# A change to a kernel

A Trainium2 kernel in raw Bass. Each change is traced through the code before it is run; then its result is given, and at the end why.

## The inputs

The reference program's inputs, by name, type and shape:

~~~text
x: float32 [8, 128, 512]
ctx_4096: float32 [8, 128, 512]
mask_BxSxS2_ff1: float32 [8, 128, 128]
mask_BxSxS2_bk0: bool [8, 128, 128]
L0_xattn_wq: float32 [512, 4096]
L0_xattn_wk: float32 [512, 1024]
L0_xattn_wv: float32 [512, 1024]
L0_xattn_wo: float32 [4096, 512]
L0_ffn_w12: float32 [1024, 512]
L0_ffn_b12: float32 [1024]
L0_ffn_w3: float32 [512, 512]
L0_ffn_b3: float32 [512]
L1_xattn_position_bias: float32 [32, 128, 128]
L1_xattn_ln_weight: float32 [512]
L1_xattn_w_q: float32 [4096, 512]
L1_xattn_w_k: float32 [4096, 512]
L1_xattn_w_v: float32 [4096, 512]
L1_xattn_w_out: float32 [512, 4096]
L1_ffn_Wq: float32 [64, 512]
L1_ffn_Wr: float32 [48, 64]
L1_ffn_aux_keys: float32 [128, 64]
L1_ffn_aux_values: float32 [128, 512]
L1_ffn_Wvd: float32 [32, 512]
L1_ffn_Wvu: float32 [512, 32]
L1_ffn_Wu1: float32 [128, 512]
L1_ffn_bu1: float32 [128]
L1_ffn_Wu2: float32 [1, 128]
L1_ffn_bu2: float32 [1]
L1_ffn_gate_w1: float32 []
L1_ffn_gate_bias: float32 []
L1_ffn_log_rel: float32 [128]
~~~

## The kernel

This version passes the check below. Parts that the changes do not touch are left out, as marked.

~~~python
import concourse.bass as bass
from concourse import mybir
from contextlib import ExitStack
F32 = mybir.dt.float32
F32R = mybir.dt.float32r
ALU = mybir.AluOpType
ACT = mybir.ActivationFunctionType
AX = mybir.AxisListType
B = 8
S = 128
D = 512
C = D // 128
T = B * S
HALF = 512
HD = 128
EPS = 1e-5
EXP_MAX = 80.0
MASKED = -1e30
SLOTS = 128
BOT = 64
RDIM = 48
VB = 32
ITEM = 1024
class Layer:
    def __init__(self, name, iters, heads, shared_kv, ring_base, soft_base, item_base, slots):
        self.name, self.iters, self.heads, self.shared_kv = name, iters, heads, shared_kv
        self.rope = shared_kv
        self.v_cols = HD if shared_kv else heads * HD
        self.v_units = B * self.v_cols // HALF
        self.first = [("K", 0, 0), ("K", 0, 1), ("Q", 0, 0), ("Q", 0, 1)]
        self.ring_base = ring_base
        self.items = ["O0", "QA", "KV", "QB", "O1"] if shared_kv else ["QA", "O0", "KV", "QB"]
        self.early = ["KV", "QA", "QB"] if shared_kv else ["QA", "QB", "KV"]
        self.units = [e for j in range(heads) for e in self.steps(j, False) if e[0] in ("K", "Q", "V", "O", "PV")]
        self.high = [e for e in self.units if e[0] != "O" and not (shared_kv and e[0] == "V")]
        self.loop_ring = ring_base + len(self.first)
        self.ring_end = self.loop_ring + len(self.units) * iters - len(self.first)
        self.soft_base = soft_base
        self.soft_end = soft_base + 2 * heads * iters
        self.slots = slots
        self.item_base = item_base
        self.loop_item = item_base + len(self.early)
        self.item_end = self.loop_item + len(self.items) * iters - len(self.early)
    def steps(self, j, last):
        k, q = [("K", j + 1, u) for u in range(2)], [("Q", j + 1, u) for u in range(2)]
        k_next, q_next = ([], []) if last else (self.first[:2], self.first[2:])
        v = [("V", 0, n) for n in range(self.v_units)]
        w = [("W", 0, n) for n in range(2)]
        s = [("S", j, 0), ("S", j, 1), ("N", j, 0), ("N", j, 1)]
        t = [("T", j, u) for u in range(2)]
        pv = [[("PV", h, u) for u in range(2)] for h in range(self.heads)]
        o = [[("O", p, b) for b in range(B)] for p in range(self.heads // 2)]
        item = {n: [] if last and n[0] != "O" else [("I", n, 0)] for n in self.items}
        if self.shared_kv:
            a = [("A", n, 0) for n in (k_next + q_next if j == 3 else q)]
            if j == 0:
                return item["O0"] + s + v[:1] + q[:1] + w[:1] + q[1:] + a + v[1:] + t
            if j == 1:
                return item["QA"] + s + q[:1] + w[1:] + q[1:] + a + pv[0] + t
            if j == 2:
                return item["KV"] + s + q + a + pv[1] + t
            return (item["QB"] + s + o[0] + item["O1"] + pv[2] + t + k_next + a[:1] + q_next[:1] + a[1:2] + pv[3]
                    + a[2:3] + q_next[1:] + o[1][:2] + a[3:] + o[1][2:])
        c = [] if last and j == 1 else [("C", 1 - j, u) for u in range(2)]
        if j == 0:
            return s + c + v[:2] + t + item["QA"] + v[2:] + k + item["O0"] + q + pv[0]
        return s + c + k_next + t + item["KV"] + q_next[:1] + pv[1] + q_next[1:] + item["QB"] + o[0]
    def ring(self, i, unit, back=0):
        k = self.units.index(unit)
        if isinstance(i, int) and i == self.iters - 1:
            k -= len([n for n in self.units[:k] if n in self.first])
        return (i - back) * len(self.units) + (self.loop_ring + k + 1)
    def bank(self, unit, i=0):
        k = self.units.index(unit)
        return (self.loop_ring + k) % 4
    def soft(self, i, j, u):
        return i * (2 * self.heads) + (self.soft_base + 2 * j + u + 1)
    def item(self, i, name, back=0):
        at = self.items.index(name)
        if isinstance(i, int) and i == self.iters - 1:
            at = [n for n in self.items if n[0] == "O"].index(name)
        return (i - back) * len(self.items) + (self.loop_item + at + 1)
L0 = Layer("L0", 8, 4, True, 0, 0, 0, [2, 0, 1, 2, 0])
FFN_ITEMS = ["F0", "F1", "W3a", "W3b", "F2", "F3"]
FFN_ITEM = L0.item_end
FFN_RING = L0.ring_end
FFN_J = 4
X_UNITS = [(f"X{n}", j, u) for j in range(FFN_J) for u in range(2) for n in (1, 2)]
Y_RING = FFN_RING + len(X_UNITS)
L1 = Layer("L1", 16, 2, False, Y_RING + B, L0.soft_end, FFN_ITEM + len(FFN_ITEMS), [1, 0, 1, 0])
TAIL_ITEM = L1.item_end
TAIL_RING = L1.ring_end
ITEMS = TAIL_ITEM + 1
assert FFN_RING % 4 == 0 and L1.ring_base % 4 == 0 and len(L0.units) % 4 == 0 and len(L1.units) % 4 == 0
def slot_plan():
    slot = [0, 1, 0] + L0.slots * (L0.iters - 1) + [2, 1]
    slot += [0, 1] * (len(FFN_ITEMS) // 2)
    slot += [0, 1, 0] + L1.slots * (L1.iters - 1) + [1]
    return slot + [0]
SLOT = slot_plan()
def loads(n):
    return sum(1 for s in SLOT[:n + 1] if s == SLOT[n])
assert len(SLOT) == ITEMS and all(SLOT[n] != SLOT[n - 1] for n in range(1, ITEMS))
ROPE_ITER = len([n for n in L0.units if n[0] in "KQ"])
ROPE_ALL = len([n for n in L0.units if n[0] in "KQ"]) * L0.iters
LN_VE = [2 * B + 1, 2 * (2 * B + 2) - 1, 3 * (2 * B + 2) - 1, 4 * (2 * B + 2) - 1 + 4 + B]
LN_MS = LN_VE[2] + 4
TAIL_STEPS = (["vd", "gmat", "rk", "var1", "query0", "query1", "rq0", "rq1", "v0", "sq0", "poly0", "cubic0", "inner0",
# ... lines 109 to 113 left out
TD = {name: n + 1 for n, name in enumerate(TAIL_STEPS)}
OUT_READY = len(TAIL_STEPS)
def xattn_ffn_kernel(nc, x, ctx_t, stream, mask0, mask1, cos_sin, ident_in, position_bias, ln_weight, b12, b3,
                     tail_wvd, tail_auxv, tail_wvu, tail_keys, tail_wr, tail_logrel, tail_cols, tail_scalars, out):
    es = ExitStack()
    with es:
        def sb(name, shape, dt=F32):
            return es.enter_context(nc.sbuf_tensor(name, shape, dt))
        def sem(name):
            return es.enter_context(nc.semaphore(name))
        cT = [sb(f"cT_{p}", [128, C, T], F32R) for p in ("hi", "lo")]
        xT = [sb(f"xT_{p}", [128, C, T], F32R) for p in ("hi", "lo")]
        VO = [sb(f"VO_{p}", [128, 4 * T], F32R) for p in ("hi", "lo")]
        OT = [v[:, 2 * T:4 * T].rearrange("p (h t) -> p h t", h=2) for v in VO]
        GT = [v[:, :].rearrange("p (j t) -> p j t", j=4) for v in VO]
        W = {n: [sb(f"w{n}_{p}", [128, ITEM], F32R) for p in ("hi", "lo")] for n in ("QA", "QB", "KV", "O")}
        QT = [sb(f"QT_{p}", [128, T], F32R) for p in ("hi", "lo")]
        KT = [sb(f"KT_{p}", [128, T], F32R) for p in ("hi", "lo")]
        PT = [sb(f"PT_{p}", [128, 2, HALF], F32R) for p in ("hi", "lo")]
# ... lines 133 to 136 left out
        rot = sb("rot", [128, 2, HALF])
        prod = sb("prod", [128, 2, HALF])
        table = sb("table", [128, 2, HD])
        comb = rot
        vtmp = sb("vtmp", [128, HALF])
        ctx_raw = [t[:].rearrange("p a n -> p (a n)") for t in (rot, prod, probs)] + [raw[2][:]]
        lnw = sb("lnw", [128, D])
        ident = sb("ident", [128, 128])
# ... lines 145 to 169 left out
        query = neg[:].rearrange("p b s -> p (b s)")
        rq = prod[:].rearrange("p a s -> p (a s)")
        allones = sb("allones", [128, 128])
        ring = [es.enter_context(nc.psum_tensor(f"ring{n}", [128, HALF], F32)) for n in range(4)]
        score = [es.enter_context(nc.psum_tensor(f"score{n}", [128, HALF], F32)) for n in range(2)]
        turned = [es.enter_context(nc.psum_tensor(f"turned{n}", [128, HALF], F32)) for n in range(2)]
# ... lines 176 to 184 left out
        rope_sum = sem("rope_sum")
        rope_hi = sem("rope_hi")
        rope_ready = sem("rope_ready")
        s_filled = sem("s_filled")
        masked_ready = sem("masked_ready")
# ... lines 190 to 224 left out
        out_done = sem("out_done")
        def both(pair, fn):
            return [fn(t) for t in pair]
        PARTS = ((0, 0), (0, 1), (1, 0))
        def weights_of(layer, kind, j):
            if layer.shared_kv:
                name, half = ("KV", "KV".index(kind)) if kind in "KV" else (("QA", "QB")[j // 2], j % 2)
            else:
                name, half = ("QA", "QB")[j], 0 if kind == "Q" else 1
            return [w[:, half * HALF:(half + 1) * HALF].rearrange("p (c d) -> p c d", c=C) for w in W[name]]
        def item_of(layer, kind, j):
            if layer.shared_kv:
                return "KV" if kind in "KV" else ("QA", "QB")[j // 2]
            return ("QA", "QB")[j]
        def values(layer, part):
            return VO[part][:, 0:B * layer.v_cols].rearrange("p (b n) -> p b n", b=B)
        def destination(layer, unit):
            kind, j, u = unit
            if kind == "Q":
                return both(QT, lambda t: t[:, u * HALF:(u + 1) * HALF])
            if kind == "K":
                return both(KT, lambda t: t[:, u * HALF:(u + 1) * HALF])
            if kind == "V":
                return both(VO, lambda t: t[:, u * HALF:(u + 1) * HALF])
            return both(OT, lambda t: t[:, j % 2, u * HALF:(u + 1) * HALF])
        def rope_count(layer, i, unit):
            order = [n for n in layer.units if n[0] in "KQ"]
            if i is None:
                return layer.first.index(unit) + 1
            return i * len(order) + (len(layer.first) + order.index(unit) + 1)
        def hi_count(layer, i, unit):
            order = layer.high
            base = 0 if layer is L0 else HI_L1
            if i is None:
                return base + layer.first.index(unit) + 1
            k = order.index(unit)
            if isinstance(i, int) and i == layer.iters - 1:
                k -= len([n for n in order[:k] if n in layer.first])
            return i * len(order) + (base + len(layer.first) + k + 1)
        HI_L1 = len(L0.high) * L0.iters
        def ring_count(layer, i, unit):
            return layer.ring_base + layer.first.index(unit) + 1 if i is None else layer.ring(i, unit)
        def ring_bank(layer, i, unit):
            if i is None:
                return (layer.ring_base + layer.first.index(unit)) % 4
            if isinstance(i, int):
                return (layer.ring(i, unit) - 1) % 4
            return layer.bank(unit)
        def is_rope(layer, unit):
            return layer.rope and unit[0] in "KQ"
        DEST = {"KV": "KV", "QA": "QA", "QB": "QB", "O0": "O", "O1": "O"}
        def freed_by(layer, i, name):
            if name == "KV":
                return layer.ring(i, ("V", 0, layer.v_units - 1))
            if layer.shared_kv:
                if name == "QA":
                    return layer.ring(i, ("Q", 1, 1))
                if name == "QB":
                    return layer.ring(i, ("Q", 3, 1))
                if name == "O1":
                    return layer.ring(i, ("O", 0, B - 1))
                return layer.ring(i, ("O", 1, B - 1), back=1) if not isinstance(i, int) else layer.ring(i - 1, ("O", 1, B - 1))
            if name == "QA":
                return i * len(layer.units) + layer.loop_ring
            if name == "QB":
                return layer.ring(i, ("Q", 1, 1))
            return layer.ring(i, ("O", 0, B - 1), back=1) if not isinstance(i, int) else layer.ring(i - 1, ("O", 0, B - 1))
        def item_plan(layer, i, last, name):
            n = layer.item(i, name)
            if isinstance(n, int):
                return n, SLOT[n - 1], 16 * loads(n - 1)
            k = layer.items.index(name)
            slot = layer.slots[k]
            each = layer.slots.count(slot)
            return n, slot, i * (16 * each) + 16 * loads(layer.loop_item + k)
        def loop(eng, layer, body):
            with eng.Fori(0, layer.iters - 1) as i:
                body(i, False)
            body(layer.iters - 1, True)
        block = es.enter_context(nc.Block())
        @block.sync
        def _(sp):
            def load(n):
                if n >= 2:
                    sp.wait_ge(w_ready, n - 1)
                sp.dma_start(raw[SLOT[n]][:], stream[n * 128:(n + 1) * 128, :]).then_inc(raw_in[SLOT[n]], 16)
            def layer_loads(layer):
                for n in range(layer.item_base + 2 * (layer is L0), layer.loop_item):
                    load(n)
                def body(i, last):
                    for name in layer.items:
                        if last and name[0] != "O":
                            continue
                        if not layer.shared_kv and name == "QA":
                            sp.wait_ge(comb_ready, i * 4 + 2)
                            sp.dma_start(table[:, 0, :], position_bias[bass.ds(i * (2 * S) + 2 * S, S), :]).then_inc(bias_in[0], 16)
                        if not layer.shared_kv and name == "KV":
                            sp.wait_ge(comb_ready, i * 4 + 4)
                            sp.dma_start(table[:, 1, :], position_bias[bass.ds(i * (2 * S) + 3 * S, S), :]).then_inc(bias_in[1], 16)
# ... lines 324 to 346 left out
        def _(act):
# ... lines 348 to 357 left out
            def high(dest, n, slot, count):
                act.wait_ge(raw_in[slot], count)
                act.activation(dest, raw[slot][:], ACT.Copy).then_inc(w_hi, 1)
            def normed(stage):
                act.wait_ge(ln_step, LN_VE[stage])
                act.activation(sd[:], ve[:], ACT.Sqrt).then_inc(ln_sqrt, 1)
                if stage == 2:
                    act.wait_ge(ln_step, LN_MS)
                    act.activation(msq[:], msq[:], ACT.Sqrt).then_inc(ln_sqrt, 1)
                for b in range(B):
                    act.wait_ge(y_turned, stage * B + b + 1)
                    act.activation(xT[0][:, :, b * S:(b + 1) * S],
                                   turned[b % 2][:].rearrange("p (c t) -> p c t", c=C), ACT.Copy).then_inc(y_hi, 1)
            def evacuate(layer, i, unit):
                act.wait_ge(ring_filled, ring_count(layer, i, unit))
                bank = ring[ring_bank(layer, i, unit)]
                if is_rope(layer, unit):
                    n = rope_count(layer, i, unit)
                    if not isinstance(n, int) or n > 2:
                        act.wait_ge(rope_sum, n - 2)
                    buf = rot[:, unit[2], :]
                    act.activation(buf[0:64, :], bank[64:128, :], ACT.Copy)
                    act.activation(buf[64:128, :], bank[0:64, :], ACT.Copy).then_inc(hi_done, 1)
                else:
                    act.activation(destination(layer, unit)[0], bank[:], ACT.Copy).then_inc(hi_done, 1)
            def exponentials(layer, i, j, u):
                act.wait_ge(max_ready, layer.soft(i, j, u))
                for t in range(4):
                    p = probs[:, u, t * S:(t + 1) * S]
                    ins = act.activation(p, p, ACT.Exp, bias=nmax[:, u, t:t + 1], accum_out=ssum[:, u, t:t + 1])
                ins.then_inc(exp_done, 1)
            def values_high(layer, i, n):
                act.wait_ge(v_turned, i * 2 + n + 1)
                act.activation(VO[0][:, n * HALF:(n + 1) * HALF], turned[n][:], ACT.Copy).then_inc(v_hi, 1)
            def turned_high(layer, i, j, u):
                act.wait_ge(t_filled, layer.soft(i, j, u))
                act.activation(PT[0][:, u, :], turned[u][:], ACT.Copy).then_inc(pt_hi, 1)
            def attention(layer):
                free = {"KV": Y_RING + B, "QA": FFN_RING + 12, "QB": FFN_RING + 16}
                for k, name in enumerate(layer.early):
# ... lines 398 to 401 left out
                    if layer is L0 and name == "KV":
                        for c in range(1, C):
                            context_high(c)
                for unit in layer.first[:2]:
                    evacuate(layer, None, unit)
                normed(0 if layer is L0 else 2)
                for unit in layer.first[2:]:
                    evacuate(layer, None, unit)
                def item(i, last, name):
                    n, slot, count = item_plan(layer, i, last, name)
                    act.wait_ge(ring_filled, freed_by(layer, i, name))
                    high(W[DEST[name]][0][:], n, slot, count)
                def body(i, last):
                    for j in range(layer.heads):
                        for unit in layer.steps(j, last):
# ... lines 417 to 422 left out
                            elif unit[0] == "I":
                                item(i, last, unit[1])
                            elif unit in layer.high:
                                evacuate(layer, i, unit)
                loop(act, layer, body)
            def context_high(c):
                act.wait_ge(ctx_in[c], 16)
                act.activation(cT[0][:, c, :], ctx_raw[c], ACT.Copy).then_inc(ctx_hi, 1)
# ... lines 431 to 435 left out
            def ffn_item(name):
                n = FFN_ITEM + FFN_ITEMS.index(name)
                act.wait_ge(ring_filled, free[name])
                high(W[dest[name]][0][:], n + 1, SLOT[n], 16 * loads(n))
# ... lines 440 to 442 left out
            for j in range(FFN_J):
                for u in range(2):
# ... lines 445 to 447 left out
                    act.wait_ge(ring_freed, FFN_RING + 2 * k + 2)
                    act.activation(GT[0][:, j, u * HALF:(u + 1) * HALF], prod[:, u, :], ACT.Copy).then_inc(g_hi, 1)
                    if u == 0 and j in (1, 2):
                        ffn_item(("F2", "F3")[j - 1])
            act.wait_ge(x_plus, B)
            act.dma_start(lnw[:], ln_weight.partition_broadcast(128)).then_inc(row_in, 16)
            act.dma_start(raw[2][:, 0:B * S // 4].bitcast(mybir.dt.uint8).rearrange("p (b k) -> p b k", b=B),
                          mask1.rearrange("b q k -> q b k")).then_inc(mask_in, 16)
            act.wait_ge(rope_ready, ROPE_ALL)
            act.dma_start(table[:, 0, :], position_bias[0:S, :]).then_inc(bias_in[0], 16)
            act.dma_start(table[:, 1, :], position_bias[S:2 * S, :]).then_inc(bias_in[1], 16)
# ... lines 459 to 479 left out
        def _(pe):
            def ring_wait(n):
                if isinstance(n, int) and n <= 4:
                    return
                pe.wait_ge(ring_freed, n - 4)
            def project(layer, i, unit):
# ... lines 486 to 490 left out
                for c in range(C):
                    if layer is L0 and i is None and unit == layer.first[0]:
                        pe.wait_ge(ctx_ready, c + 1)
                    for k, (a, b) in enumerate(PARTS):
# ... lines 495 to 510 left out
            def output(layer, i, unit):
                _, pair, b = unit
                n = ring_count(layer, i, unit)
                ring_wait(n)
                bank = ring[ring_bank(layer, i, unit)]
                for h in range(2):
                    for k, (a, e) in enumerate(PARTS):
                        mm = pe.matmul(bank[:], OT[a][:, h, b * S:(b + 1) * S], W["O"][e][:, h * D:(h + 1) * D],
                                       start=(h == 0 and k == 0), stop=(h == 1 and k == 2))
                mm.then_inc(ring_filled, 1)
            def scores(layer, i, j, u):
                unit = ("Q", j, u)
                if layer.rope and j > 0:
                    pe.wait_ge(rope_ready, rope_count(layer, i, unit))
                elif layer.rope:
                    pe.wait_ge(rope_ready, i * ROPE_ITER + (len(layer.first) - 1 + u))
                elif j > 0:
                    pe.wait_ge(ring_freed, ring_count(layer, i, unit))
                else:
                    pe.wait_ge(ring_freed, i * len(layer.units) + (layer.loop_ring + layer.units.index(unit) + 1 - len(layer.units)))
                for t in range(4):
                    at = (4 * u + t) * S
# ... lines 533 to 536 left out
            def turn_values(layer, i, n):
                pe.wait_ge(ring_freed, layer.ring(i, ("V", 0, n)))
                if n == 1:
                    pe.wait_ge(pt_ready, layer.soft(i, 0, n))
                for t in range(4):
                    mm = pe.transpose(turned[n][:, t * S:(t + 1) * S], vtmp[:, t * S:(t + 1) * S], ident[:])
                mm.then_inc(v_turned, 1)
            def turn_probs(layer, i, j, u):
                pe.wait_ge(p_ready, layer.soft(i, j, u))
                if layer is L0 and j == 0 and u == 0:
                    pe.wait_ge(v_ready, i * 2 + 1)
                for t in range(4):
                    mm = pe.transpose(turned[u][:, t * S:(t + 1) * S], probs[:, u, t * S:(t + 1) * S], ident[:])
                mm.then_inc(t_filled, 1)
            def attend(layer, i, j, u):
                head = 0 if layer.shared_kv else j
                v = [values(layer, p) for p in range(2)]
                unit = ("PV", j, u)
                ring_wait(ring_count(layer, i, unit))
                pe.wait_ge(pt_ready, layer.soft(i, j, u))
                if j == 0 and layer.shared_kv:
                    pe.wait_ge(v_ready, i * 2 + u + 1)
                elif j == 0:
                    pe.wait_ge(ring_freed, layer.ring(i, ("V", 0, (u + 1) * layer.v_units // 2 - 1)))
                bank = ring[ring_bank(layer, i, unit)]
# ... lines 562 to 566 left out
                mm.then_inc(ring_filled, 1)
            def outputs(layer, i, pair, b):
                if b == 0:
                    pe.wait_ge(w_ready, layer.item(i, f"O{pair}"))
                if b % 4 == 0:
                    pe.wait_ge(ring_freed, ring_count(layer, i, ("PV", 2 * pair + 1, b // 4)))
                output(layer, i, ("O", pair, b))
            def turn_rows(stage):
                for b in range(B):
                    pe.wait_ge(y_ready, stage * B + b + 1)
                    if stage * B + b >= 2:
                        pe.wait_ge(y_lo, stage * B + b - 1)
                    src = probs[:, b % 2, :]
                    for c in range(C):
                        mm = pe.transpose(turned[b % 2][:, c * 128:(c + 1) * 128], src[:, c * 128:(c + 1) * 128], ident[:])
                    mm.then_inc(y_turned, 1)
            def attention(layer):
                stage = 0 if layer is L0 else 2
                pe.wait_ge(w_ready, layer.item_base + layer.early.index(item_of(layer, "K", 0)) + 1)
                for unit in layer.first[:2]:
                    project(layer, None, unit)
                turn_rows(stage)
                pe.wait_ge(w_ready, layer.item_base + layer.early.index("QA") + 1)
                for unit in layer.first[2:]:
                    pe.wait_ge(y_lo, stage * B + 4 * (unit[2] + 1))
                    project(layer, None, unit)
                pe.wait_ge(w_ready, layer.loop_item)
                if layer is L1:
                    pe.wait_ge(ring_freed, layer.loop_ring)
                def weights_wait(i, unit):
                    kind, j, _ = unit
                    if kind != "V" and j == 0:
                        pe.wait_ge(w_ready, layer.item(i, item_of(layer, kind, 0)))
                    else:
                        name = "KV" if kind == "V" else item_of(layer, kind, j)
                        pe.wait_ge(w_ready, i * len(layer.items) + (layer.loop_item - len(layer.items) + layer.items.index(name) + 1))
                def body(i, last):
                    for j in range(layer.heads):
                        for unit in layer.steps(j, last):
                            if unit in layer.units and unit[0] in "KQV" and unit[2] == 0:
                                weights_wait(i, unit)
                            if unit[0] == "S":
                                scores(layer, i, *unit[1:])
                            elif unit[0] == "T":
                                turn_probs(layer, i, *unit[1:])
                            elif unit[0] == "PV":
                                attend(layer, i, *unit[1:])
                            elif unit[0] == "O":
                                outputs(layer, i, *unit[1:])
                            elif unit[0] == "W":
                                turn_values(layer, i, unit[2])
                            elif unit[0] == "V" and not layer.shared_kv:
                                project_values(layer, i, unit)
                            elif unit in layer.units:
                                project(layer, i, unit)
                loop(pe, layer, body)
# ... lines 623 to 703 left out
        def _(dve):
# ... lines 705 to 707 left out
            def step():
                Steps.n += 1
                return Steps.n
            def stats_of(b, added=None):
                if added is not None:
                    dve.wait_ge(ring_freed, added)
                dve.bn_stats(stats[:, b, :], xs[:, b, :]).then_inc(ln_step, 1)
                step()
            def means():
                for b in range(B):
                    if b == 0:
                        dve.wait_ge(ln_step, Steps.n)
                    dve.bn_aggr(mv[:, b, :], stats[:, b, :]).then_inc(ln_step, 1)
                    step()
            def lower(stage, b):
                dve.wait_ge(y_hi, stage * B + b + 1)
                dst = slice(b * S, (b + 1) * S)
                dve.tensor_tensor(xT[1][:, :, dst], turned[b % 2][:].rearrange("p (c t) -> p c t", c=C),
                                  xT[0][:, :, dst].bitcast(F32), ALU.subtract).then_inc(y_lo, 1)
            def normed(stage):
                means()
                dve.wait_ge(ln_step, Steps.n)
                dve.tensor_scalar(ve[:], mv[:, :, 1], EPS, None, ALU.add).then_inc(ln_step, 1)
                assert step() == LN_VE[stage], (stage, Steps.n)
                dve.wait_ge(ln_sqrt, stage + 1 + (stage == 3))
# ... lines 733 to 739 left out
                if stage == 2:
                    dve.tensor_scalar(msq[:], msq[:], EPS, None, ALU.add).then_inc(ln_step, 1)
                    assert step() == LN_MS, Steps.n
                    dve.wait_ge(ln_sqrt, stage + 2)
# ... lines 744 to 746 left out
                for b in range(B):
# ... lines 748 to 752 left out
                    if stage != 2:
                        dve.tensor_scalar(y, xs[:, b, :], mv[:, b, 0:1], rstd[:, b:b + 1], ALU.subtract, ALU.mult).then_inc(y_ready, 1)
                    else:
                        if b >= 2:
                            dve.wait_ge(x_plus, B + b - 1)
                        y2 = prod[:, b % 2, :]
                        dve.tensor_scalar(y2, xs[:, b, :], mv[:, b, 0:1], rstd[:, b:b + 1], ALU.subtract, ALU.mult).then_inc(ln_step, 1)
                        dve.wait_ge(ln_step, step())
                        dve.scalar_tensor_tensor(y, y2, rrms[:, b:b + 1], lnw[:], ALU.mult, ALU.mult).then_inc(y_ready, 1)
                    if b >= 1:
                        lower(stage, b - 1)
                lower(stage, B - 1)
            def lows(layer, i, unit):
                hi, lo = destination(layer, unit)
                dve.wait_ge(hi_done, hi_count(layer, i, unit))
                dve.tensor_tensor(lo, ring[ring_bank(layer, i, unit)][:], hi.bitcast(F32), ALU.subtract).then_inc(ring_freed, 1)
            def rope_cos(layer, i, unit):
                n = rope_count(layer, i, unit)
                dve.wait_ge(hi_done, hi_count(layer, i, unit))
                if not isinstance(n, int) or n > 2:
                    dve.wait_ge(rope_ready, n - 2)
                dve.tensor_tensor(prod[:, unit[2], :].rearrange("p (b t) -> p b t", b=4),
                                  ring[ring_bank(layer, i, unit)][:].rearrange("p (b t) -> p b t", b=4),
                                  table[:, 0:1, :].to_broadcast([128, 4, HD]), ALU.mult).then_inc(ring_freed, 1)
            def rope_add(layer, i, unit):
                n = rope_count(layer, i, unit)
                dve.wait_ge(rope_sin, n)
                dve.wait_ge(ring_freed, ring_count(layer, i, unit))
                p = prod[:, unit[2], :]
                dve.tensor_tensor(p, p, rot[:, unit[2], :], ALU.add).then_inc(rope_sum, 1)
                dve.wait_ge(rope_sum, n)
                dve.tensor_copy(destination(layer, unit)[0], p).then_inc(rope_hi, 1)
            def evacuate(layer, i, units):
                for k, unit in enumerate(units):
                    if not is_rope(layer, unit):
                        lows(layer, i, unit)
                        continue
                    rope_cos(layer, i, unit)
                    if k >= 1:
                        rope_add(layer, i, units[k - 1])
                if is_rope(layer, units[-1]):
                    rope_add(layer, i, units[-1])
            def mask_and_max(layer, i, j, u):
                dve.wait_ge(s_filled, layer.soft(i, j, u))
                if layer is L1:
                    dve.wait_ge(comb_ready, i * 4 + 2 * j + u + 1)
                p4 = probs[:, u, :].rearrange("p (b k) -> p b k", b=4)
                s4 = score[u][:].rearrange("p (b k) -> p b k", b=4)
                add = neg[:, 4 * u:4 * u + 4, :] if layer is L0 else comb[:, u, :].rearrange("p (b k) -> p b k", b=4)
                dve.tensor_tensor(p4, s4, add, ALU.add).then_inc(masked_ready, 1)
                dve.wait_ge(masked_ready, layer.soft(i, j, u))
                dve.tensor_reduce(nmax[:, u, :], p4, AX.X, ALU.max, negate=True).then_inc(max_ready, 1)
            def inverse_sum(layer, i, j, u):
                dve.wait_ge(exp_done, layer.soft(i, j, u))
                if layer is L0:
                    dve.reciprocal(rsum[:, u, :], ssum[:, u, :]).then_inc(rsum_ready, 1)
                else:
                    dve.reciprocal(sinv[:, u, :], ssum[:, u, :]).then_inc(inv_ready, 1)
                    dve.wait_ge(inv_ready, i * 4 + 2 * j + u + 1)
                    dve.scalar_tensor_tensor(rsum[:, u, :], nmax[:, u, :], -0.5 * MASKED, sinv[:, u, :],
                                             ALU.is_lt, ALU.mult).then_inc(rsum_ready, 1)
            def add_output(layer, i, unit):
                b = unit[2]
                dve.wait_ge(ring_filled, ring_count(layer, i, unit))
                dve.tensor_tensor(xs[:, b, :], ring[ring_bank(layer, i, unit)][:], xs[:, b, :], ALU.add).then_inc(ring_freed, 1)
            def values_low(layer, i, n):
                cols = slice(n * HALF, (n + 1) * HALF)
                dve.wait_ge(v_hi, i * 2 + n + 1)
                dve.tensor_tensor(VO[1][:, cols], turned[n][:], VO[0][:, cols].bitcast(F32), ALU.subtract).then_inc(v_ready, 1)
            def turned_low(layer, i, j, u):
                dve.wait_ge(pt_hi, layer.soft(i, j, u))
                dve.tensor_tensor(PT[1][:, u, :], turned[u][:], PT[0][:, u, :].bitcast(F32), ALU.subtract).then_inc(pt_ready, 1)
            def attention(layer):
                evacuate(layer, None, layer.first[:2])
                if layer is L0:
                    dve.wait_ge(x_in, 16)
                    for b in range(B):
                        stats_of(b)
                    normed(0)
                    dve.wait_ge(mask_in, 16)
                    dve.tensor_scalar(neg[:], neg[:], 0.0, MASKED, ALU.is_equal, ALU.mult).then_inc(neg_ready, 1)
                    dve.wait_ge(neg_ready, 2)
                else:
                    normed(2)
                evacuate(layer, None, layer.first[2:])
                if layer is L1:
                    dve.wait_ge(x_plus, 2 * B)
                def body(i, last):
                    for j in range(layer.heads):
                        for unit in layer.steps(j, last):
                            if unit[0] == "S":
                                mask_and_max(layer, i, *unit[1:])
                            elif unit[0] == "N":
                                inverse_sum(layer, i, *unit[1:])
                            elif unit[0] == "T":
                                turned_low(layer, i, *unit[1:])
                            elif unit[0] == "O":
                                add_output(layer, i, unit)
                                if last and unit[1] == layer.heads // 2 - 1 and unit[2] >= 1:
                                    stats_of(unit[2] - 1, ring_count(layer, i, unit) - 1)
                            elif unit[0] == "W":
                                values_low(layer, i, unit[2])
                            elif unit[0] == "A":
                                rope_add(layer, i, unit[1])
                            elif unit not in layer.units:
                                pass
                            elif unit[0] == "V" and layer.shared_kv:
                                dve.wait_ge(ring_filled, ring_count(layer, i, unit))
                                dve.tensor_copy(vtmp[:], ring[ring_bank(layer, i, unit)][:]).then_inc(ring_freed, 1)
                            elif is_rope(layer, unit):
                                rope_cos(layer, i, unit)
                            else:
                                lows(layer, i, unit)
                loop(dve, layer, body)
            for c in range(C):
                dve.wait_ge(ctx_hi, c + 1)
                dve.tensor_tensor(cT[1][:, c, :], ctx_raw[c], cT[0][:, c, :].bitcast(F32), ALU.subtract).then_inc(ctx_ready, 1)
            dve.wait_ge(small_in, 48)
            dve.wait_ge(ctx_ready, C)
            attention(L0)
            stats_of(B - 1, L0.ring_end)
            normed(1)
            def bounded(k):
                dve.wait_ge(ring_filled, FFN_RING + 2 * k + 1)
                dve.tensor_scalar(rot[:, k % 2, :], ring[(FFN_RING + 2 * k) % 4][:], bcol[:, k // 2:k // 2 + 1], -EXP_MAX,
                                  ALU.add, ALU.max).then_inc(g_pre, 1)
            bounded(0)
            for j in range(FFN_J):
                for u in range(2):
# ... lines 882 to 885 left out
                    dve.wait_ge(gate_exp, k + 1)
                    dve.tensor_scalar(r, r, 1.0, None, ALU.add).then_inc(g_step, 1)
                    dve.wait_ge(g_step, 2 * k + 1)
                    dve.reciprocal(r, r).then_inc(g_step, 1)
# ... lines 890 to 893 left out
                    if k >= 2:
                        dve.wait_ge(g_lo, k - 1)
                    dve.scalar_tensor_tensor(prod[:, u, :], ring[(FFN_RING + 2 * k + 1) % 4][:], bcol[:, FFN_J + j:FFN_J + j + 1], r,
                                             ALU.add, ALU.mult).then_inc(ring_freed, 1)
                    dve.wait_ge(g_hi, k + 1)
                    cols = slice(u * HALF, (u + 1) * HALF)
                    dve.tensor_tensor(GT[1][:, j, cols], prod[:, u, :], GT[0][:, j, cols].bitcast(F32), ALU.subtract).then_inc(g_lo, 1)
            dve.wait_ge(x_plus, B)
            for b in range(B):
# ... lines 903 to 912 left out
            def mark(name):
                names.append(name)
                assert name not in TD or TD[name] == len(names), (name, len(names))
                return len(names)
            stats_of(B - 1, TAIL_RING)
# ... lines 918 to 926 left out
            normed(3)
            dve.tensor_scalar(col[:, 0, :], msq[:], 1.0, None, ALU.add).then_inc(tail_dve, 1)
            mark("var1")
            def gelu_inner(u):
                dve.wait_ge(tail_pe, 6 + u)
                v, w = probs[:, u, :], rot[:, u, :]
                dve.tensor_scalar(v, ring[1 + u][:], tcols[:, 0:1], None, ALU.add).then_inc(tail_dve, 1)
                dve.wait_ge(tail_dve, mark(f"v{u}"))
                dve.tensor_tensor(w, v, v, ALU.mult).then_inc(tail_dve, 1)
# ... lines 936 to 939 left out
                dve.wait_ge(tail_dve, mark(f"cubic{u}"))
                dve.tensor_scalar(w, w, -0.5 * EXP_MAX, None, ALU.max).then_inc(tail_dve, 1)
                mark(f"inner{u}")
            def gelu(u):
                v, w = probs[:, u, :], rot[:, u, :]
                dve.wait_ge(tail_act, 2 + u)
                dve.tensor_scalar(w, w, 1.0, None, ALU.add).then_inc(tail_dve, 1)
                dve.wait_ge(tail_dve, mark(f"e1{u}"))
                dve.reciprocal(w, w).then_inc(tail_dve, 1)
                dve.wait_ge(tail_dve, mark(f"sig{u}"))
                dve.tensor_tensor(w, w, v, ALU.mult).then_inc(tail_dve, 1)
                mark(f"gelu{u}")
# ... lines 952 to 1004 left out
            dve.wait_ge(tail_act, 4 + B)
            dve.tensor_scalar(col[:, 4, :], col[:, 4, :], 1.0, None, ALU.add).then_inc(tail_dve, 1)
            dve.wait_ge(tail_dve, mark("l1"))
            dve.reciprocal(col[:, 4, :], col[:, 4, :]).then_inc(tail_dve, 1)
# ... lines 1009 to 1012 left out
            dve.wait_ge(tail_dve, mark("l4"))
            dve.tensor_scalar(col[:, 6, :], col[:, 6, :], 0.5, 1.0 / 1.5, ALU.subtract, ALU.mult).then_inc(tail_dve, 1)
            dve.wait_ge(tail_dve, mark("l5"))
            dve.tensor_scalar(col[:, 6, :], col[:, 6, :], 0.0, 1.0, ALU.max, ALU.min).then_inc(tail_dve, 1)
            dve.wait_ge(tail_dve, mark("l6"))
            dve.tensor_scalar(col[:, 7, :], col[:, 6, :], tsc[:, 0:1], tsc[:, 1:2], ALU.mult, ALU.add).then_inc(tail_dve, 1)
            dve.wait_ge(tail_dve, mark("l7"))
            dve.tensor_scalar(col[:, 7, :], col[:, 7, :], -EXP_MAX, None, ALU.max).then_inc(tail_dve, 1)
            mark("gate_in")
            dve.wait_ge(tail_act, 5 + B)
            dve.tensor_scalar(col[:, 8, :], col[:, 8, :], 1.0, None, ALU.add).then_inc(tail_dve, 1)
            dve.wait_ge(tail_dve, mark("g1"))
            dve.reciprocal(col[:, 8, :], col[:, 8, :]).then_inc(tail_dve, 1)
            dve.wait_ge(tail_dve, mark("g2"))
            dve.scalar_tensor_tensor(col[:, 9, :], col[:, 8, :], 0.05, col[:, 8, :], ALU.is_ge, ALU.mult).then_inc(tail_dve, 1)
            dve.wait_ge(tail_act, 5 + B)
            dve.reciprocal(col[:, 0, :], col[:, 11, :]).then_inc(tail_dve, 1)
            mark("gate")
            dve.wait_ge(tail_dve, mark("isum"))
            dve.tensor_tensor(col[:, 0, :], col[:, 0, :], col[:, 9, :], ALU.mult).then_inc(tail_dve, 1)
            dve.wait_ge(tail_dve, mark("scale"))
            for u in range(2):
                dve.tensor_tensor(A3[:, 4 * u:4 * u + 4, :], A3[:, 4 * u:4 * u + 4, :],
                                  col[:, 0, 4 * u:4 * u + 4].rearrange("p (b a) -> p b a", a=1).to_broadcast([128, 4, SLOTS]),
                                  ALU.mult).then_inc(tail_dve, 1)
                mark(("weights0", "weights")[u])
            for u in range(2):
                dve.wait_ge(tail_pe, 16 + u)
                dve.tensor_copy(rot[:, u, :], score[u][:]).then_inc(tail_dve, 1)
                mark(("wT0", "wT")[u])
            assert len(names) == OUT_READY, len(names)
            for b in range(B):
                dve.wait_ge(tail_pe, 18 + b)
                if b == 0:
                    dve.wait_ge(x_plus, 3 * B)
                dve.tensor_tensor(xs[:, b, :], ring[b % 4][:], xs[:, b, :], ALU.add).then_inc(tail_dve, 1)
        @block.gpsimd
        def _(pool):
            def low(dest_hi, dest_lo, n, slot):
                pool.wait_ge(w_hi, n)
                pool.tensor_tensor(dest_lo, raw[slot][:], dest_hi.bitcast(F32), ALU.subtract).then_inc(w_ready, 1)
            def rope_sin_of(layer, i, unit):
                pool.wait_ge(hi_done, hi_count(layer, i, unit))
                r = rot[:, unit[2], :].rearrange("p (b t) -> p b t", b=4)
                pool.tensor_tensor(r, r, table[:, 1:2, :].to_broadcast([128, 4, HD]), ALU.mult).then_inc(rope_sin, 1)
            def rope_low(layer, i, unit):
                hi, lo = destination(layer, unit)
                pool.wait_ge(rope_hi, rope_count(layer, i, unit))
                pool.tensor_tensor(lo, prod[:, unit[2], :], hi.bitcast(F32), ALU.subtract).then_inc(rope_ready, 1)
            def normalise(layer, i, j, u):
                p = probs[:, u, :].rearrange("p (b k) -> p b k", b=4)
                pool.wait_ge(rsum_ready, layer.soft(i, j, u))
                pool.tensor_tensor(p, p, rsum[:, u, :].rearrange("p (b a) -> p b a", a=1).to_broadcast([128, 4, S]),
                                   ALU.mult).then_inc(p_ready, 1)
            def combine(i, j, u, count):
                h = table[:, j:j + 1, :].to_broadcast([128, 4, S])
                if u == 0:
                    pool.wait_ge(bias_in[j], i * 16 + 16)
                if count is not None:
                    pool.wait_ge(masked_ready, count)
                pool.tensor_tensor(comb[:, u, :].rearrange("p (b k) -> p b k", b=4), neg[:, 4 * u:4 * u + 4, :], h,
                                   ALU.add).then_inc(comb_ready, 1)
            def attention(layer):
                for k, name in enumerate(layer.early):
                    n = layer.item_base + k
                    low(W[name][0][:], W[name][1][:], n + 1, SLOT[n])
                if layer is L0:
                    units = layer.first
                    for pair in (units[:2], units[2:]):
                        for k in range(3):
                            if k < 2:
                                rope_sin_of(layer, None, pair[k])
                            if k >= 1:
                                rope_low(layer, None, pair[k - 1])
                else:
                    for b in range(B):
                        pool.wait_ge(y_ready, 2 * B + b + 1)
                        pool.tensor_tensor(xs[:, b, :], xs[:, b, :], prod[:, b % 2, :], ALU.add).then_inc(x_plus, 1)
                    pool.wait_ge(neg_ready, 3)
                    combine(0, 0, 0, None)
                    combine(0, 0, 1, None)
                def item(i, last, name):
                    n, slot, _ = item_plan(layer, i, last, name)
                    d = W[DEST[name]]
                    low(d[0][:], d[1][:], n, slot)
                def body(i, last):
                    for j in range(layer.heads):
                        for unit in layer.steps(j, last):
                            if unit[0] == "N":
                                normalise(layer, i, *unit[1:])
                            elif is_rope(layer, unit):
                                rope_sin_of(layer, i, unit)
                            elif unit[0] == "A":
                                rope_low(layer, i, unit[1])
                            elif unit[0] == "C":
                                _, head, u = unit
                                combine(i + j, head, u, layer.soft(i, j, u))
                            elif unit[0] == "I":
                                item(i, last, unit[1])
                loop(pool, layer, body)
            pool.wait_ge(small_in, 48)
            attention(L0)
            dest = {"F0": "QA", "F1": "QB", "W3a": "KV", "W3b": "O", "F2": "QA", "F3": "QB"}
            for k, name in enumerate(FFN_ITEMS[:4]):
                low(W[dest[name]][0][:], W[dest[name]][1][:], FFN_ITEM + k + 1, SLOT[FFN_ITEM + k])
            pool.wait_ge(row_in, 16)
            for b in range(B):
                pool.wait_ge(y_ready, B + b + 1)
                pool.tensor_tensor(xs[:, b, :], xs[:, b, :], lnw[:], ALU.add).then_inc(x_plus, 1)
            for k, name in enumerate(FFN_ITEMS[4:]):
                low(W[dest[name]][0][:], W[dest[name]][1][:], FFN_ITEM + k + 5, SLOT[FFN_ITEM + k + 4])
            attention(L1)
            low(W["QA"][0][:], W["QA"][1][:], ITEMS, SLOT[TAIL_ITEM])
            for b in range(B):
                pool.wait_ge(y_ready, 3 * B + b + 1)
                pool.tensor_tensor(xs[:, b, :], xs[:, b, :], probs[:, b % 2, :], ALU.add).then_inc(x_plus, 1)
def kernel(**inputs):
    import numpy as np
    import concourse.bacc as bacc
    from concourse.bass_utils import run_bass_kernel_spmd
    a = {k: np.asarray(v) for k, v in inputs.items()}
    def by_head(w):
        n = w.shape[1] // HD
        return w.reshape(C, 128, n, HD).transpose(2, 1, 0, 3).reshape(n, 128, C * HD)
    def pairs(w, v):
        return np.concatenate([w, v], axis=-1)
    def wo_items(w):
        return w.reshape(-1, 2, HD, D).transpose(0, 2, 1, 3).reshape(-1, 128, 2 * D)
    def ordered(layer, tables):
        items = [tables[n][0] for n in layer.early]
        for i in range(layer.iters):
            for n in layer.items:
                if n[0] == "O":
                    items.append(tables[n][i])
                elif i + 1 < layer.iters:
                    items.append(tables[n][i + 1])
        return items
# ... lines 1150 to 1160 left out
    def chunked(w):
        return w.reshape(C, 128, -1).transpose(1, 0, 2).reshape(128, -1)
# ... lines 1163 to 1165 left out
    freq = (1.0 / 10000.0 ** (np.arange(0, HD, 2, dtype=np.float32) / HD)).astype(np.float32)
    angle = (np.arange(S, dtype=np.float32)[:, None] * freq[None, :]).T
    root = float(HD) ** -0.25
    cos, sin = np.cos(angle) * root, np.sin(angle) * root
# ... lines 1170 to 1193 left out
    args = {k: nc.dram_tensor(f"in_{k}", v.shape, mybir.dt.from_np(v.dtype), kind="ExternalInput").ap() for k, v in arrays.items()}
    out = nc.dram_tensor("out_0", (B, S, D), F32, kind="ExternalOutput").ap()
# ... lines 1196 to 1199 left out
~~~

## The check

Each version is built for the chip and then run in the instruction-level simulator with its race detector on. The run must end, and the outputs must be finite and agree with the reference within bounds. A version can fail by a data race, a semaphore race, a deadlock, NaN or inf, wrong values, a read of memory that it has not written, or a refusal by the build. The simulator fills memory that was never written with NaN and refuses most reads of bytes that still belong to an earlier tile.

## Change 1, to the kernel above

~~~diff
--- before.py
+++ after.py
@@ -46,7 +46,7 @@
         k_next, q_next = ([], []) if last else (self.first[:2], self.first[2:])
         v = [("V", 0, n) for n in range(self.v_units)]
         w = [("W", 0, n) for n in range(2)]
-        s = [("S", j, 0), ("S", j, 1), ("N", j, 0), ("N", j, 1)]
+        s = [("S", j, 0), ("S", j, 1)] + [("L", j - 1, u) for u in range(2) if 1 <= j] + [("N", j, 0), ("N", j, 1)]
         t = [("T", j, u) for u in range(2)]
         pv = [[("PV", h, u) for u in range(2)] for h in range(self.heads)]
         o = [[("O", p, b) for b in range(B)] for p in range(self.heads // 2)]
@@ -781,7 +781,10 @@
                 p = prod[:, unit[2], :]
                 dve.tensor_tensor(p, p, rot[:, unit[2], :], ALU.add).then_inc(rope_sum, 1)
                 dve.wait_ge(rope_sum, n)
-                dve.tensor_copy(destination(layer, unit)[0], p).then_inc(rope_hi, 1)
+                hi, lo = destination(layer, unit)
+                dve.tensor_copy(hi, p).then_inc(rope_hi, 1)
+                dve.wait_ge(rope_hi, n)
+                dve.tensor_tensor(lo, p, hi.bitcast(F32), ALU.subtract).then_inc(rope_ready, 1)
             def evacuate(layer, i, units):
                 for k, unit in enumerate(units):
                     if not is_rope(layer, unit):
@@ -844,7 +847,7 @@
                                 mask_and_max(layer, i, *unit[1:])
                             elif unit[0] == "N":
                                 inverse_sum(layer, i, *unit[1:])
-                            elif unit[0] == "T":
+                            elif unit[0] == "L" or unit[0] == "T" and j == layer.heads - 1:
                                 turned_low(layer, i, *unit[1:])
                             elif unit[0] == "O":
                                 add_output(layer, i, unit)
@@ -1055,10 +1058,6 @@
                 pool.wait_ge(hi_done, hi_count(layer, i, unit))
                 r = rot[:, unit[2], :].rearrange("p (b t) -> p b t", b=4)
                 pool.tensor_tensor(r, r, table[:, 1:2, :].to_broadcast([128, 4, HD]), ALU.mult).then_inc(rope_sin, 1)
-            def rope_low(layer, i, unit):
-                hi, lo = destination(layer, unit)
-                pool.wait_ge(rope_hi, rope_count(layer, i, unit))
-                pool.tensor_tensor(lo, prod[:, unit[2], :], hi.bitcast(F32), ALU.subtract).then_inc(rope_ready, 1)
             def normalise(layer, i, j, u):
                 p = probs[:, u, :].rearrange("p (b k) -> p b k", b=4)
                 pool.wait_ge(rsum_ready, layer.soft(i, j, u))
@@ -1077,13 +1076,8 @@
                     n = layer.item_base + k
                     low(W[name][0][:], W[name][1][:], n + 1, SLOT[n])
                 if layer is L0:
-                    units = layer.first
-                    for pair in (units[:2], units[2:]):
-                        for k in range(3):
-                            if k < 2:
-                                rope_sin_of(layer, None, pair[k])
-                            if k >= 1:
-                                rope_low(layer, None, pair[k - 1])
+                    for unit in layer.first:
+                        rope_sin_of(layer, None, unit)
                 else:
                     for b in range(B):
                         pool.wait_ge(y_ready, 2 * B + b + 1)
@@ -1102,8 +1096,6 @@
                                 normalise(layer, i, *unit[1:])
                             elif is_rope(layer, unit):
                                 rope_sin_of(layer, i, unit)
-                            elif unit[0] == "A":
-                                rope_low(layer, i, unit[1])
                             elif unit[0] == "C":
                                 _, head, u = unit
                                 combine(i + j, head, u, layer.soft(i, j, u))
~~~

### Trace

1. The diff in order.
 - `steps`: `s` gains `("L", j-1, 0)` and `("L", j-1, 1)` between the S and N entries when j >= 1. Both layers share this list.
 - `rope_add`: VectorE now also waits on `rope_hi` and writes the low half of QT/KT from `prod`, incrementing `rope_ready`.
 - VectorE `body`: `turned_low` runs on "L", and on "T" only when j is the last head. This moves reads of `turned[u]`, writes of `PT[1]` and increments of `pt_ready`.
 - GpSimd: `rope_low` is removed, along with both of its callers (prologue and "A" branch).

2. Does the new entry disturb the derived counts? `self.units` keeps only kinds K, Q, V, O and PV, so "L" does not enter. Ring numbers, `high` and `soft` are unchanged. On TensorE "L" meets `elif unit in layer.units`, which is false. On GpSimd, `is_rope` tests `unit[0] in "KQ"`, and "L" is not in it. ScalarE's middle branches are left out, and its last printed branch tests `layer.high`, which has no "L". On VectorE a "T" with j below the last head reaches `elif unit not in layer.units: pass`. The condition groups as L or (T and last head), as intended.

3. Rope on VectorE. For the first pair the order is cos(K0), cos(K1), add(K0), add(K1). add(K0) waits `rope_sum` 1, copies to hi, waits `rope_hi` 1, subtracts, and raises `rope_ready` to 1. The wait between copy and subtract matters, because the Trainium skill says in its VectorE page that consecutive operations there do not make a read-after-write safe. It is present. All operands are SBUF, FP32 or a bitcast of F32R, starting at partition 0.

4. Can `rope_cos` now wait on a later instruction of its own queue? It waits `rope_ready` n-2. Q0 of the first set has n=3 and needs 1, already issued. In head 3 of a middle trip the order is K0 (n), K1 (n+1), A(K0), Q0 (n+2, needs n), A(K1), PV3, A(Q0), Q1 (n+3, needs n+1). Each needed A is earlier in the queue. In head 0, Q0 and Q1 need only counts from the previous trip. This place cannot block.

5. With the GpSimd waits on `rope_hi` gone, does `rope_sin_of` overwrite `rot` too early? ScalarE refills `rot` only after `rope_sum` n-2, and GpSimd waits for the matching `hi_done`. The low half's write over QT follows the same VectorE point as the hi copy. In head 0, A(Q1,1) comes after `mask_and_max(0,1)`, which waits for `s_filled`. The reload of `table` waits `rope_ready` at `ROPE_ALL`, and each such increment follows the `rope_sin` wait. These close.

6. L0, iteration 0, heads 0 to 1. `soft(0,0,0)`=1 and `soft(0,0,1)`=2. No PV stands in head 0. VectorE passes over T(0) and enters head 1: S(1,0), S(1,1), L(0,0), L(0,1), N. `mask_and_max` waits for scores that TensorE issues after `turn_probs(0)`; ScalarE's `turned_high` answers `t_filled`, so L finds `pt_hi` at 1 and 2 in turn, and `pt_ready` reaches 2.

7. TensorE head 1 next projects Q(2,0), then `turn_values(1)` waits `pt_ready` 2. VectorE issues L(0,1) before its own Q(2,0) and W entries, so this is met without a cycle. `attend(0,u)` follows and is met too.

8. Does `mask_and_max(1,u)` overwrite `probs` while the transposes of head 0 still read it, now that `turned_low(0)` comes after? It waits `s_filled` from a later TensorE matmul. The PSUM page states that matmuls start and complete in program order, so the transposes are done. The middle heads repeat this: L(1) precedes pv[1] in head 2, and L(2) precedes pv[2] in head 3. Head 3 takes T directly, before pv[3]. The last trip drops only loads, K/Q units and their A entries. L0 therefore ends with `pt_ready` = 2*4*8 = 64.

9. Is a turned bank overwritten before its delayed reader? In L0 `attend(j-1,u)` waits for `pt_ready` ahead of `turn_probs(j,u)` on the same queue, and `turn_values(1)` waits `pt_ready` itself. In head 1, `attend(0,1)` waits for `v_ready` before T(1,1) reuses `turned[1]`. This holds.

10. L1 has a different list. `heads`=2, `v_units` = 8*256/512 = 4, `soft_base`=64. For j=0: `return s + c + v[:2] + t + item["QA"] + v[2:] + k + item["O0"] + q + pv[0]`. Thus PV(0,0) and PV(0,1) stand in the same head step as T(0). Head 1 starts with S(1,0), S(1,1), L(0,0), L(0,1). The deferral crosses the PV units here. What does VectorE do at PV(0,0)?

11. PV(0,0) is in `layer.units`, is neither "V" with shared values nor a rope unit, and so reaches `lows(layer, i, unit)`. That waits `dve.wait_ge(hi_done, hi_count(layer, i, unit))`. ScalarE's increment comes from `evacuate`, since `high` excludes only O (and V for shared values), and starts with `act.wait_ge(ring_filled, ring_count(layer, i, unit))`.

12. That `ring_filled` increment is TensorE's `attend(L1, 0, 0, 0)`. Before its matmuls it has `pe.wait_ge(pt_ready, layer.soft(i, j, u))`, with `soft(0,0,0)` = 64+0+0+1 = 65. Some lines of `attend` are left out, but this wait and the closing increment are printed. `pt_ready` stands at 64.

13. Could anything else raise `pt_ready` to 65? The printed increment is in `turned_low`, called only by VectorE's "L"/"T" branch. T(0,0) was skipped because j=0 is not `heads - 1` = 1. L(0,0) lies in head 1, after VectorE's own PV(0,0) and PV(0,1) in head 0. VectorE takes its queue strictly in order, so it cannot reach L.

14. The cycle closes: VectorE at lows(PV(0,0)) needs ScalarE's hi copy; ScalarE needs TensorE's attend; TensorE needs `pt_ready` 65; VectorE gives that only after lows(PV(0,0)). It stands in L1's first trip, and no timing avoids it.

15. Weighing: the rope move and L0's deferral are ordered by the lines in steps 3 to 9, and no race or illegal operand showed before L1. L1's head-0 step places PV before the deferred `turned_low`, which makes a certain wait cycle among three engines. The forecast is a deadlock in L1, head 0.

Verdict before the run: it deadlocks (chance of passing: 2 in 100).

### Result

The version deadlocked.

~~~text
DeadlockException: Deadlock detected!
simulate(): machine quiescent with 8 timeline(s) still parked — deadlock:
  Core 0: DVE waits for ACT, ACT waits for PE, PE waits for DVE.
  The program has branches, so an instruction said to be still to come may never run.
  Core 0: DVE is stuck at I-4805 (TensorTensor, kernel.py:768): hi_done (Sem108) is 156 and must be >= 157. ACT I-812 (Activation, kernel.py:382) adds 1 on each pass of its loop, and ACT is stuck in that loop at I-868; 27 more instructions would add to it.
  Core 0: ACT is stuck at I-868 (Activation, kernel.py:382): ring_filled (Sem107) is 324 and must be >= 325. PE I-2859 (Matmult, kernel.py:508) adds 1 on each pass of its loop, and PE is stuck in that loop at I-3023; 43 more instructions would add to it.
  Core 0: PE is stuck at I-3023 (EventSemaphore, just before kernel.py:565): pt_ready (Sem123) is 64 and must be >= 65. DVE I-4829 (TensorTensor, kernel.py:827) would add 1, but comes 11 instructions after I-4805, where DVE is stuck; 7 more instructions would add to it.
  Core 0: SP is stuck at I-5522 (FusedRegOps, just before kernel.py:320): comb_ready (Sem135) is 4 and must be >= 6. PL I-5426 (TensorTensor, kernel.py:1072) adds 1 on each pass of its loop, and PL is stuck in that loop at I-5440; 5 more instructions would add to it.
  Core 0: PL is stuck at I-5440 (TensorTensor, kernel.py:1064): rsum_ready (Sem119) is 66 and must be >= 67. DVE I-4763 (TensorScala
~~~

## Trying a fix

Steps 10 to 14 found this: DVE's `hi_done` 156/157 is `lows` of PV(0,0), ACT's `ring_filled` 324/325 its evacuation, PE's `pt_ready` 64/65 `attend`. A repair must run L1's `turned_low(0,u)` before that `lows`; SP and PL (cut message) merely follow.

~~~diff
--- before.py
+++ after.py
@@ -47,5 +47,5 @@
         v = [("V", 0, n) for n in range(self.v_units)]
         w = [("W", 0, n) for n in range(2)]
-        s = [("S", j, 0), ("S", j, 1)] + [("L", j - 1, u) for u in range(2) if 1 <= j] + [("N", j, 0), ("N", j, 1)]
+        s = [("S", j, 0), ("S", j, 1)] + [("L", j - 1, u) for u in range(2) if self.shared_kv and 1 <= j] + [("N", j, 0), ("N", j, 1)]
         t = [("T", j, u) for u in range(2)]
         pv = [[("PV", h, u) for u in range(2)] for h in range(self.heads)]
@@ -848,5 +848,5 @@
                             elif unit[0] == "N":
                                 inverse_sum(layer, i, *unit[1:])
-                            elif unit[0] == "L" or unit[0] == "T" and j == layer.heads - 1:
+                            elif unit[0] == "L" or unit[0] == "T" and (not layer.shared_kv or j == layer.heads - 1):
                                 turned_low(layer, i, *unit[1:])
                             elif unit[0] == "O":
~~~

L1 regains the passing kernel's order: both T entries raise `pt_ready` before PV(0,0). Dropping L1's "L" entries leaves one increment per `soft` count. L0 keeps the deferral, whose PV units come a head later, and the rope move stays. The failed run went through L0 without a reported race. A fault hidden in L1 or the tail, for instance in left-out lines that touch `prod`, is the remaining risk and looks small. Chance of passing: 93 in 100.

The patched version passed the check.

The run confirms that L1's head 0 now goes through and that the rope move and L0's deferral pass; the patched version was not run on a chip. The patch cures the fault but gives up L1's deferral; "L" entries just before `pv[0]` in L1's head-0 list could keep part of it. "must run L1's `turned_low(0,u)` before that `lows`" holds for u=0 only: u=1 need precede only PV(0,1)'s `lows`.

## Why change 1 failed

The deciding rule, from the code, is that an increment must not stand on an in-order queue behind an instruction that depends on it through other engines. Before the change, `turned_low` ran at every T, ahead of `pv[0]`. The Trainium skill's TensorE page calls the VectorE queue strict FIFO, and its hang page lists unsatisfiable waits as a cause, so a chip would hang too (not run).

The trace in hindsight. The forecast was right, by the real cause. Steps 10 to 14 decided it, and they hold. Step 12 rested on a partly omitted `attend`; the message confirms that TensorE stopped at `pt_ready`. Step 2 left ScalarE's middle branches open. Step 3's words on operand types fit the inputs; `hi` and `lo` are written as F32R with no bitcast. The first result shows that L0 ran to its end; the patched version, which keeps the rope move and L0's deferral, settles those for the simulator only.

To carry over. When a shared step list defers a producer to the next head, walk each layer's own list. Check that nothing ahead of the deferred point on the producer's own queue waits, directly or through other queues, for a consumer of the deferred increment or for work queued behind that consumer.
